# Query chunking of the attention pass: a near-even split of the tail, and the per-chunk weighting of the listed-edge contributions

A Trainium2 kernel in Tile, reviewed for correctness before it was run.

## The reference

~~~python
import numpy as np
import jax
import jax.numpy as jnp
def _softmax(x, axis=-1):
    return jax.nn.softmax(x, axis=axis)
def _gelu(x):
    return jax.nn.gelu(x, approximate=True)
def _silu(x):
    return jax.nn.silu(x)
def _sigmoid(x):
    return jax.nn.sigmoid(x)
def _layernorm(x, axis=-1, eps=1e-5):
    m = jnp.mean(x, axis=axis, keepdims=True)
    v = jnp.var(x, axis=axis, keepdims=True)
    return (x - m) / jnp.sqrt(v + eps)
def _scatter_add(tgt, idx, src, axis=0):
    return tgt.at[idx].add(src)
def _segment_sum(src, seg, n):
    return jax.ops.segment_sum(src, seg, n)
kernel_name = 'mk_adj_preln_d2_adj_128_7e5ce6'
def setup_inputs(seed: int = 0):
    np.random.seed(seed)
    _w = jnp.asarray
    def _rec_inputs():
        import jax
        import jax.numpy as jnp
        _gk = jax.random.key(seed)
        x = -0.000929 + 1 * jax.random.normal(jax.random.fold_in(_gk, 1), (3327, 128), jnp.float32)
        _w = (1.0 + jnp.arange(3327, dtype=jnp.float32)) ** -0.5
        _w = _w / _w.mean()
        _pij = jnp.clip(0.00120228 * _w[:, None] * _w[None, :], 0.0, 1.0)
        _a = jax.random.uniform(jax.random.fold_in(_gk, 2), (3327, 3327)) < _pij
        _a = jnp.logical_or(_a, jnp.eye(3327, dtype=bool))
        _af = _a.astype(jnp.float32)
        _af = _af * jax.random.uniform(jax.random.fold_in(_gk, 3), (3327, 3327), jnp.float32, 0.05, 1)
        adj = _af
        return x, adj
    x, adj = _rec_inputs()
    def _L0_gnn_setup():
        import jax, jax.numpy as jnp
        import numpy as np
        N = 8192
        F = 128
        key = jax.random.key(seed)
        k1, k2, k3 = jax.random.split(key, 3)
        x = jax.random.normal(k1, (N, F), dtype=jnp.float32)
        adj = jax.random.uniform(k2, (N, N), dtype=jnp.float32)
        limit = float(np.sqrt(6.0 / (F + F)))
        weight = jax.random.uniform(k3, (F, F), dtype=jnp.float32, minval=-limit, maxval=limit)
        return {'x': x, 'adj': adj, 'weight': weight}
    _L0_gnn_all = _L0_gnn_setup()
    _L0_gnn_in = {k: v for k, v in _L0_gnn_all.items() if k in ('weight', )}
    del _L0_gnn_all
    def _L1_gnn_setup():
        import jax, jax.numpy as jnp
        import numpy as np
        N = 1024
        D = 128
        H = 8
        key = jax.random.key(seed)
        ks = jax.random.split(key, 7)
        s = (D * H) ** (-0.5)
        return {'x': jax.random.normal(ks[0], (N, D), dtype=jnp.float32), 'spatial_encoding': jax.random.normal(ks[1], (N, N), dtype=jnp.float32), 'edge_encoding': jax.random.normal(ks[2], (N, N), dtype=jnp.float32), 'Wq': jax.random.normal(ks[3], (D * H, D), dtype=jnp.float32) * s, 'Wk': jax.random.normal(ks[4], (D * H, D), dtype=jnp.float32) * s, 'Wv': jax.random.normal(ks[5], (D * H, D), dtype=jnp.float32) * s, 'Wo': jax.random.normal(ks[6], (D, D * H), dtype=jnp.float32) * s}
    _L1_gnn_all = _L1_gnn_setup()
    _L1_gnn_in = {k: v for k, v in _L1_gnn_all.items() if k in ('Wq', 'Wk', 'Wv', 'Wo', )}
    del _L1_gnn_all
    return {
        "x": x,
        "adj": adj,
        "L0_gnn_weight": _L0_gnn_in["weight"],
        "L1_gnn_Wq": _L1_gnn_in["Wq"],
        "L1_gnn_Wk": _L1_gnn_in["Wk"],
        "L1_gnn_Wv": _L1_gnn_in["Wv"],
        "L1_gnn_Wo": _L1_gnn_in["Wo"],
    }
def reference(x, adj, L0_gnn_weight, L1_gnn_Wq, L1_gnn_Wk, L1_gnn_Wv, L1_gnn_Wo):
    import jax
    import jax.numpy as jnp
    def _L0_gnn_ref(x, adj, weight):
        import jax, jax.numpy as jnp
        import numpy as np
        N = 8192
        F = 128
        n = adj.shape[0]
        adj_hat = adj + jnp.eye(n, dtype=adj.dtype)
        deg = jnp.sum(adj_hat, axis=1)
        d_inv_sqrt = (deg + 1e-08) ** (-0.5)
        support = d_inv_sqrt[:, None] * adj_hat * d_inv_sqrt[None, :]
        out = jnp.matmul(jnp.matmul(support, x), weight)
        return jax.nn.relu(out)
    def _L1_gnn_ref(x, spatial_encoding, edge_encoding, Wq, Wk, Wv, Wo):
        import jax, jax.numpy as jnp
        import numpy as np
        N = 1024
        D = 128
        H = 8
        n, d = x.shape
        h = Wq.shape[0] // d
        scale = d ** (-0.5)
        q = (x @ Wq.T).reshape(d, n, h)
        k = (x @ Wk.T).reshape(d, n, h)
        v = (x @ Wv.T).reshape(d, n, h)
        a = jnp.einsum('dnh,dmh->dnm', q, k) * scale
        a = a + spatial_encoding + edge_encoding
        a = jax.nn.softmax(a, axis=2)
        out = jnp.einsum('dnm,dmh->dnh', a, v)
        out = out.reshape(n, h * d)
        return out @ Wo.T
    h = jnp.maximum(_layernorm(x, axis=-1), 0.0)
    x = x + _L0_gnn_ref(h, adj, L0_gnn_weight)
    h = jnp.maximum(_layernorm(x, axis=-1), 0.0)
    x = x + _L1_gnn_ref(h, adj, adj, L1_gnn_Wq, L1_gnn_Wk, L1_gnn_Wv, L1_gnn_Wo)
    return x
_drawn_inputs = setup_inputs
def setup_inputs(seed=0):
    import zlib
    import numpy as np
    out = dict(_drawn_inputs(seed))
    spreads = {}
    factors = {'L1_gnn_Wq': 8.0, 'L1_gnn_Wk': 8.0, 'L1_gnn_Wv': 6.345, 'L1_gnn_Wo': 8.0}
    for name, (base, spread) in spreads.items():
        noise = np.random.default_rng([zlib.crc32(name.encode()), seed]).standard_normal(out[name].shape)
        drawn = base * np.exp(spread * noise) if base else spread * noise
        out[name] = jnp.asarray(drawn.astype(out[name].dtype))
    for name, factor in factors.items():
        out[name] = (out[name] * factor).astype(out[name].dtype)
    return out
~~~

## The kernel before

This version passed the check below.

Parts that the change does not touch are left out, as marked.

~~~python
from contextlib import ExitStack
from functools import partial
import concourse.bass as bass
import concourse.tile as tile
from concourse import mybir
from concourse._compat import with_exitstack
from concourse.masks import make_identity
F32 = mybir.dt.float32
F32R = mybir.dt.float32r
U32 = mybir.dt.uint32
AF = mybir.ActivationFunctionType
ALU = mybir.AluOpType
AX = mybir.AxisListType
PSUM = bass.MemoryType.PSUM
DRAM = bass.MemoryType.DRAM
P = 128
N = 3327
D = 128
H = 8
E = D * H
NT = (N + P - 1) // P
MJ = NT
W = 512
MP = MJ * P
JH = MJ // 2
KQ = MP // 8
GH = 8
C = 16
U = 16
LATE = 6
SEGMENTS = [0, *(4 * k * k for k in range(2, 29)), N]
NS = len(SEGMENTS) - 1
SLOTS = [135, 27, *[20] * 4, *[15] * 6, *[13] * (NT - 12)]
FIRST_SLOT = [sum(SLOTS[:t]) for t in range(NT + 1)]
MODERATE = 20.0
NO_EDGE = -1.0e30
X = H + 2
R = 32
LOWEST = -3.0e38
LN_EPS = 1e-5
DEG_EPS = 1e-8
class Later:
    def __init__(self):
        self.now, self.steps, self.n = 0, [], 0
    def __call__(self, tiles, step):
        self.n += 1
        self.steps.append((self.now + tiles, self.n, step))
    def run(self, upto):
        while found := sorted(x for x in self.steps if x[0] <= upto):
            self.steps.remove(found[0])
# ... lines 51 to 56 left out
def rows_of(t: int) -> int:
    return min(P, N - t * P)
@with_exitstack
def kernel_body(
# ... lines 61 to 71 left out
):
    nc = tc.nc
    const = ctx.enter_context(tc.tile_pool(name="const", bufs=1))
    dram = ctx.enter_context(tc.tile_pool(name="dram", bufs=1, space=DRAM))
    ident = const.tile([P, P], F32, name="ident")
    make_identity(nc, ident)
    eps = const.tile([P, 1], F32, name="eps")
    nc.gpsimd.memset(eps, LN_EPS)
    q_d = dram.tile([D, N * H], F32, name="q_d")
    k_d = dram.tile([D, N * H], F32, name="k_d")
    v_d = dram.tile([D + 4, N * H], F32, name="v_d")
    o_d = dram.tile([D, N, H], F32, name="o_d")
    x1_d = dram.tile([N, D], F32, name="x1_d")
    qt_d = dram.tile([(D + 3) * C, MP], F32, name="qt_d")
    kt_d = dram.tile([(D + 3) * C, MP], F32, name="kt_d")
    zeros_d = dram.tile([2, W], F32, name="zeros_d")
    kn_d = dram.tile([N, E], F32, name="kn_d")
    vn_d = dram.tile([N, E + P], F32, name="vn_d")
    edges_d = dram.tile([N, D + 3, X], F32, name="edges_d")
    few = const.tile([1, 1], mybir.dt.int32, name="few")
    edge_adj = const.tile([P, FIRST_SLOT[-1]], F32, name="edge_adj")
    edge_col = const.tile([P, FIRST_SLOT[-1]], mybir.dt.int32, name="edge_col")
    nc.vector.memset(edge_adj, 0.0)
    def layernorm_relu(pool, h, xt, r):
        stats = pool.tile([P, nc.vector.BN_STATS_DIM], F32, tag="ln_stats", name="ln_stats")
        nc.vector.bn_stats(stats[:r], xt)
        mv = pool.tile([P, nc.vector.BN_AGGR_DIM], F32, tag="ln_mv", name="ln_mv")
        nc.vector.bn_aggr(mv[:r], stats[:r])
        rstd = pool.tile([P, 1], F32, tag="ln_rstd", name="ln_rstd")
        nc.scalar.activation(rstd[:r], mv[:r, 1:2], AF.Sqrt, bias=eps[:r])
        nc.vector.reciprocal(rstd[:r], rstd[:r])
        shift = pool.tile([P, 1], F32, tag="ln_shift", name="ln_shift")
        nc.vector.tensor_scalar(
            shift[:r], mv[:r, 0:1], rstd[:r], -1.0, ALU.mult, ALU.mult
        )
        nc.scalar.activation(h, xt, AF.Relu, bias=shift[:r], scale=rstd[:r])
    def find_edges(pool, t, a, r, unfit, whole, places):
        rounds = 2 if t == 0 else 1
        n = rounds * NS * 8
        value = pool.tile([P, 2, NS, 8], F32, tag="value", name="value")
        at = pool.tile([P, 2, NS, 8], U32, tag="at", name="at")
# ... lines 113 to 124 left out
        column = pool.tile([P, 2 * NS * 8], F32, tag="column", name="column")
# ... lines 126 to 128 left out
        nc.vector.tensor_tensor(
            column[:r, :n], column[:r, :n],
            whole[:r, :rounds].rearrange("p i k x -> p (i k x)"), ALU.add,
        )
        missed = pool.tile([P, 2], F32, tag="missed", name="missed")
# ... lines 134 to 139 left out
        top = pool.tile([P, 8 * turns], F32, tag=f"top{turns}", name="top")
        top_at = pool.tile([P, 8 * turns], U32, tag=f"top_at{turns}", name="top_at")
        listed = value[:r, :rounds].rearrange("p i k x -> p (i k x)")
        for i in range(turns):
            eight = slice(8 * i, 8 * i + 8)
            nc.vector.max(out=top[:r, eight], in_=listed)
            nc.vector.max_index(out=top_at[:r, eight], in_max=top[:r, eight], in_values=listed)
# ... lines 147 to 152 left out
        place = pool.tile([P, 8 * turns], F32, tag=f"place{turns}", name="place")
        nc.vector.tensor_copy(place[:r], top_at[:r])
        of = pool.tile([P, 8 * turns], F32, tag=f"of{turns}", name="of")
        if r < P:
            nc.vector.memset(of, 0.0)
        hit = pool.tile([P, 2 * NS * 8], F32, tag="hit", name="hit")
        for i in range(slots):
            nc.vector.scalar_tensor_tensor(
                hit[:r, :n], places[:r, :n], place[:r, i : i + 1], column[:r, :n],
                op0=ALU.is_equal, op1=ALU.mult, accum_out=of[:r, i : i + 1],
            )
        none = pool.tile([P, 8 * turns], F32, tag=f"none{turns}", name="none")
        nc.vector.memset(none, 8192.0)
        nc.vector.tensor_scalar(
            none[:r], top[:r], 0.0, 8192.0, ALU.is_le, ALU.mult
        )
        nc.vector.tensor_tensor(
            edge_col[:, s0 : s0 + slots], of[:, :slots], none[:, :slots], ALU.add
        )
    with (
        tc.tile_pool(name="l0", bufs=1) as l0,
        tc.tile_pool(name="small", bufs=4) as small,
    ):
        dis = l0.tile([P, NT], F32, name="dis")
        unfit = l0.tile([P, 3, NT], F32, name="unfit")
        nc.vector.memset(unfit, 0.0)
        minus_moderate = l0.tile([P, 1], F32, name="minus_moderate")
        nc.vector.memset(minus_moderate, -MODERATE)
        whole = l0.tile([P, 2, NS, 8], F32, name="whole")
        for k in range(NS):
            nc.vector.memset(whole[:, :, k, :], float(SEGMENTS[k]))
        places_i = l0.tile([P, 2 * NS * 8], mybir.dt.int32, name="places_i")
        nc.gpsimd.iota(places_i, [[1, 2 * NS * 8]], base=0, channel_multiplier=0)
        places = l0.tile([P, 2 * NS * 8], F32, name="places")
        nc.vector.tensor_copy(places, places_i)
        hs = l0.tile([P, NT, D], F32, name="hs")
        x_sb = l0.tile([P, NT, D], F32, name="x_sb")
        w0_sb = l0.tile([D, D], F32, name="w0_sb")
        nc.scalar.dma_start(out=w0_sb, in_=w0)
        wqkv = l0.tile([D, 3, E], F32, name="wqkv")
# ... lines 193 to 199 left out
        with (
            tc.tile_pool(name="adj_rows", bufs=4) as adj_rows,
            tc.tile_pool(name="junk", bufs=1) as junk,
            tc.tile_pool(name="found", bufs=2) as found,
        ):
            for t in range(NT):
                r = rows_of(t)
                a = adj_rows.tile([P, N], F32, tag="a", name="a")
                nc.sync.dma_start(out=a[:r], in_=adj[t * P : t * P + r, :])
                deg = small.tile([P, 1], F32, tag="deg", name="deg")
                by = junk.tile([P, N], F32, tag="by", name="by")
                nc.scalar.activation(by[:r], a[:r], AF.Copy, accum_out=deg[:r])
                nc.scalar.activation(
                    by[:r], a[:r], AF.Relu, bias=minus_moderate[:r],
                    accum_out=unfit[:r, 0, t : t + 1],
                )
                nc.scalar.activation(
                    by[:r], a[:r], AF.Relu, scale=-1.0, accum_out=unfit[:r, 1, t : t + 1]
                )
                find_edges(found, t, a, r, unfit, whole, places)
                nc.vector.tensor_scalar(
                    deg[:r], deg[:r], 1.0, DEG_EPS, ALU.add, ALU.add
                )
                nc.scalar.activation(deg[:r], deg[:r], AF.Sqrt)
                nc.vector.reciprocal(dis[:r, t : t + 1], deg[:r])
                h = small.tile([P, D], F32, tag="h", name="h")
                layernorm_relu(small, h[:r], x_sb[:r, t, :], r)
                nc.vector.tensor_scalar_mul(hs[:r, t, :], h[:r], dis[:r, t : t + 1])
        with (
            tc.tile_pool(name="adj_cols", bufs=2) as adj_cols,
            tc.tile_pool(name="work", bufs=2) as work,
            tc.tile_pool(name="ps_agg", bufs=2, space=PSUM) as ps_agg,
            tc.tile_pool(name="ps_z", bufs=2, space=PSUM) as ps_z,
            tc.tile_pool(name="ps_tr", bufs=2, space=PSUM) as ps_tr,
            tc.tile_pool(name="ps_qkv", bufs=2, space=PSUM) as ps_qkv,
        ):
            ps = ps_tr.tile([D, P], F32, tag="tr", name="tr_unfit")
            peak = small.tile([P, 1], F32, tag="deg", name="peak")
# ... lines 238 to 241 left out
            for n0 in range(0, N, W):
                w = min(W, N - n0)
                at = adj_cols.tile([P, NT, W], F32, tag="at", name="at")
                for t0 in range(0, NT - 1, 5):
                    nc.sync.dma_start(
                        out=at[:, t0 : t0 + 5, :w],
                        in_=adj_t[t0 * P : (t0 + 5) * P, n0 : n0 + w].rearrange(
                            "(t p) n -> p t n", p=P
                        ),
                    )
                nc.sync.dma_start(
                    out=at[: N - full, NT - 1, :w], in_=adj_t[full:, n0 : n0 + w]
                )
                agg = ps_agg.tile([D, W], F32, tag="agg", name="agg")
                for t in range(NT):
# ... lines 257 to 261 left out
                    if t == 0:
                        for c0 in range(0, w, P):
                            own = (n0 + c0) // P
                            ro = rows_of(own)
                            nc.tensor.matmul(
# ... lines 267 to 269 left out
                agg_sb = work.tile([D, W], F32, tag="agg_sb", name="agg_sb")
                nc.vector.tensor_copy(agg_sb[:, :w], agg[:, :w])
                for c0 in range(0, w, P):
                    t = (n0 + c0) // P
                    r = rows_of(t)
                    z = ps_z.tile([P, D], F32, tag="z", name="z")
# ... lines 276 to 278 left out
                    y = work.tile([P, D], F32, tag="y", name="y")
                    nc.scalar.activation(y[:r], z[:r], AF.Relu, scale=dis[:r, t : t + 1])
                    x1 = work.tile([P, D], F32, tag="x1", name="x1")
                    nc.vector.tensor_add(x1[:r], y[:r], x_sb[:r, t, :])
                    nc.scalar.dma_start(out=x1_d[t * P : t * P + r, :], in_=x1[:r])
                    h = work.tile([P, D], F32, tag="h1", name="h1")
                    layernorm_relu(small, h[:r], x1[:r], r)
                    tr = ps_tr.tile([D, P], F32, tag="tr", name="tr")
                    nc.tensor.transpose(tr[:, :r], h[:r], ident[:r, :r])
                    ht = work.tile([D, P], F32, tag="ht", name="ht")
                    nc.scalar.copy(ht[:, :r], tr[:, :r])
                    qkv = work.tile([P, 3, E], F32, tag="qkv", name="qkv")
                    for i, dst in enumerate((q_d, k_d, v_d)):
                        for e0 in range(0, E, 512):
                            ps = ps_qkv.tile([P, 512], F32, tag="ps", name="ps")
# ... lines 294 to 300 left out
                            elif i == 1:
                                nc.vector.tensor_copy(to, ps[:r])
                            else:
                                nc.any.tensor_copy(to, ps[:r])
                        flat = dst[:D].rearrange("a b -> (a b)").rearrange("(r c) -> r c", c=E)
# ... lines 306 to 324 left out
    with (
        tc.tile_pool(name="prep", bufs=2) as prep,
        tc.tile_pool(name="ps_prep", bufs=6, space=PSUM) as ps_prep,
    ):
        none = prep.tile([P, MP], F32, tag="none", name="none")
# ... lines 330 to 337 left out
        for g in range(D // GH):
            for which, src, dst in (("q", q_d, qt_d), ("k", k_d, kt_d)):
                nat = prep.tile([P, GH, MJ, H], F32, tag="nat", name="nat")
                nc.gpsimd.memset(nat[96:P, :, MJ - 1, :], 0.0)
                load_heads(nc.sync, nat, src, g * GH, GH)
                pad = prep.tile([P, MJ, GH, C], F32R, tag="pad", name="pad")
                pad_s = pad.rearrange("p j s h -> p s j h")
                nc.gpsimd.tensor_copy(pad_s[:, :, :, :H], nat)
                nc.vector.tensor_tensor(
                    pad_s[:, :, :, H:], nat, pad_s.bitcast(F32)[:, :, :, :H], ALU.subtract
                )
                heads_t = prep.tile([P, MP], F32R, tag="heads_t", name="heads_t")
                by_tile = heads_t.rearrange("k (p j) -> k j p", j=MJ)
                for j0 in range(0, MJ, 4):
                    nj = min(4, MJ - j0)
                    ps = ps_prep.tile([P, 4, P], F32, tag="ps", name="ps")
                    for j in range(nj):
# ... lines 355 to 359 left out
                    if (j0 // 4) % 2:
                        nc.scalar.copy(by_tile[:, j0 : j0 + nj, :], ps[:, :nj, :])
                    else:
                        nc.vector.tensor_copy(by_tile[:, j0 : j0 + nj, :], ps[:, :nj, :])
                if which == "k":
# ... lines 365 to 369 left out
    def over_edges():
        with (
            tc.tile_pool(name="ps_turn", bufs=2, space=PSUM) as ps_turn,
            tc.tile_pool(name="ps_sum", bufs=1, space=PSUM) as ps_sum,
            ExitStack() as pools,
        ):
            def turned(by_head, src, n0, w, out):
                xs = by_head.tile([P, w * H], F32, tag=f"xs{w}", name="xs")
                nc.sync.dma_start(out=xs, in_=src[:D, n0 * H : (n0 + w) * H])
                xs = xs.rearrange("d (n h) -> d h n", h=H)
                for i in range((w + P - 1) // P):
                    r = min(P, w - i * P)
                    ps = ps_turn.tile([P, H, P], F32, tag="ps", name="ps_turn")
                    for h in range(H):
# ... lines 384 to 387 left out
            with (
                tc.tile_pool(name="by_head", bufs=2) as by_head,
                tc.tile_pool(name="by_node", bufs=6) as by_node,
            ):
                for src, dst, more in ((k_d, kn_d, 0), (v_d, vn_d, P)):
                    for n0 in range(0, N, W):
                        w = min(W, N - n0)
                        rows = []
                        def row(i):
                            rows.append(
                                by_node.tile([P, E + more], F32, tag=f"row{more}", name="row")
                            )
                            if more:
                                nc.gpsimd.memset(rows[-1][:, E:], 1.0)
                            return rows[-1][:, :E]
                        turned(by_head, src, n0, w, row)
                        for i, x in enumerate(rows):
                            r = min(P, w - i * P)
                            nc.scalar.dma_start(
                                out=dst[n0 + i * P : n0 + i * P + r, :], in_=x[:r]
                            )
            gathered = pools.enter_context(tc.tile_pool(name="gathered", bufs=1))
            first = pools.enter_context(tc.tile_pool(name="first", bufs=1))
            edge = pools.enter_context(tc.tile_pool(name="edge", bufs=2))
            kgs = [gathered.tile([P, E], F32, name=f"kg{b}") for b in range(4)]
            vgs = [gathered.tile([P, E + P], F32, name=f"vg{b}") for b in range(4)]
            for tile_ in kgs + vgs:
                nc.gpsimd.memset(tile_, 0.0)
            turn = 0
            for t in range(NT):
                r, slots, s0 = rows_of(t), SLOTS[t], FIRST_SLOT[t]
                a = edge_adj[:, s0 : s0 + slots]
                factor = edge.tile([P, SLOTS[0]], F32, tag="factor", name="factor")
                bias = edge.tile([P, SLOTS[0]], F32, tag="bias", name="bias")
                nc.scalar.activation(factor[:, :slots], a, AF.Exp, scale=-2.0)
                nc.vector.tensor_scalar(
                    factor[:, :slots], factor[:, :slots], -1.0, 1.0, ALU.mult, ALU.add
                )
                nc.vector.tensor_scalar(
                    bias[:, :slots], a, 0.0, NO_EDGE, ALU.is_le, ALU.mult
                )
                nc.vector.tensor_tensor(bias[:, :slots], bias[:, :slots], a, ALU.add)
                qn = edge.tile([P, E], F32, tag="qn", name="qn")
                if r < P:
                    nc.gpsimd.memset(qn, 0.0)
                turned(edge, q_d, t * P, r, lambda i: qn)
                pool = first if t == 0 else edge
                scores = pool.tile(
                    [P, SLOTS[0] if t == 0 else SLOTS[1], D], F32,
                    tag=f"scores{t == 0}", name="scores",
                )
                def gather(buffers, table, s):
                    to = buffers[turn % len(buffers)]
                    nc.gpsimd.indirect_dma_start(
                        to, None, table[:, :],
                        bass.IndirectOffsetOnAxis(
# ... lines 444 to 448 left out
                for s in range(slots):
                    kg = gather(kgs, kn_d, s)
                    turn += 1
                    product = edge.tile([P, E], F32, tag="product", name="product")
                    nc.vector.tensor_tensor(product, kg, qn, ALU.mult)
                    nc.vector.tensor_reduce(
                        scores[:, s, :], product.rearrange("p (h d) -> p d h", h=H),
                        AX.X, ALU.add,
                    )
                    nc.scalar.activation(
                        scores[:, s, :], scores[:, s, :], AF.Identity, bias=bias[:, s : s + 1]
                    )
                found = edge.tile([P, D + 3, X], F32, tag="found", name="found")
                nc.gpsimd.memset(found[:, D:], 0.0)
                most = edge.tile([P, D], F32, tag="most", name="most")
                all_scores = scores[:, :slots]
# ... lines 465 to 468 left out
                nc.vector.tensor_tensor(
                    all_scores, all_scores,
                    most.rearrange("p (o d) -> p o d", o=1).to_broadcast([P, slots, D]),
                    ALU.subtract,
                )
                nc.scalar.activation(all_scores, all_scores, AF.Exp, scale=2.0)
                sums = ps_sum.tile([P, 3, 512], F32, tag="sums", name="sums")
                for s in range(slots):
                    vg = gather(vgs, vn_d, s)
                    turn += 1
                    part = edge.tile([P, E + P], F32, tag="part", name="part")
                    nc.vector.scalar_tensor_tensor(
                        part.rearrange("p (x d) -> p x d", d=D),
                        vg.rearrange("p (x d) -> p x d", d=D),
                        factor[:, s : s + 1],
                        scores[:, s : s + 1, :].to_broadcast([P, H + 1, D]),
                        op0=ALU.mult, op1=ALU.mult,
                    )
                    for b in range(3):
# ... lines 488 to 500 left out
    def attention(turn, sparse):
        with (
            tc.tile_pool(name="fixed", bufs=1) as fixed,
            tc.tile_pool(name="weights", bufs=14) as weights,
            tc.tile_pool(name="small", bufs=2) as small,
            tc.tile_pool(name="ps_s", bufs=2, space=PSUM) as ps_s,
            tc.tile_pool(name="ps_t", bufs=3, space=PSUM) as ps_t,
            tc.tile_pool(name="ps_o", bufs=1, space=PSUM) as ps_o,
        ):
            if not sparse:
                adj_r = [fixed.tile([P, MP], F32, name=f"adj_r{i}") for i in range(4)]
                adj_k = fixed.tile([P, 2, JH, W], F32, name="adj_k")
                sink = fixed.tile([P, 2, KQ], F32, name="sink")
                for i in range(4):
                    nc.gpsimd.memset(adj_r[i][:, N:], LOWEST)
            qs = [fixed.tile([P, W], F32R, name=f"q{b}") for b in range(4)]
            ks = [fixed.tile([P, MP // 2], F32R, name=f"k{b}") for b in range(4)]
            nats = [fixed.tile([P, 2, JH, H], F32, name=f"nat{b}") for b in range(4)]
            vs = [fixed.tile([P, 2, JH, R], F32, name=f"v{b}") for b in range(2)]
            hopes = [fixed.tile([P, 4, X], F32, name=f"hope{b}") for b in range(8)]
            tops = [fixed.tile([P, 4, 5], F32, name=f"top{b}") for b in range(4)]
            negs = [fixed.tile([P, 4], F32, name=f"neg{b}") for b in range(4)]
            halves = fixed.tile([P, 4, 2], F32R, name="halves")
# ... lines 524 to 530 left out
            for b in range(2):
                nc.gpsimd.memset(vs[b], 0.0)
                nc.gpsimd.memset(vs[b][:, :, :, H : H + 1], 1.0)
            for b in range(4):
                nc.vector.memset(tops[b], LOWEST)
                nc.vector.memset(negs[b], 0.0)
            for b in range(8):
                nc.vector.memset(hopes[b], 0.0)
            def load(d, b, n0, w):
                q = qt_d[bass.ds(d * C, C), n0 : n0 + w]
                k = kt_d[bass.ds(d * C, C), :]
                v = v_d[bass.ds(d, 2), :].rearrange("s x -> (s x)")
                to_q, to_k = qs[b % 4].bitcast(F32), ks[b % 4].bitcast(F32)
                if sparse:
                    for i in range(0, (w + P - 1) // P, 1 if w % P else w // P):
                        r = min(P, w - i * P)
                        n = 1 if w % P else w // P
                        nc.sync.dma_start(
                            out=hopes[b][:r, i : i + n, :],
                            in_=edges_d[
                                n0 + i * P : n0 + (i + n - 1) * P + r, bass.ds(d, 1), :
                            ].rearrange("(i p) o x -> p (i o) x", i=n),
                        )
                for c in range(2):
                    lo, keys = 64 * c, slice(c * MP // 2, (c + 1) * MP // 2)
                    for at, rows in (
                        (0, q), (C, q[H:]), (C + H, q[:H]), (2 * C, zeros_d[:, :w]),
# ... lines 558 to 569 left out
            def maxima(b, w):
                subs = [(i, min(P, w - i * P)) for i in range((w + P - 1) // P)]
                top, neg, q_to, k_by = tops[b % 4], negs[b % 4], qs[b % 4], ks[b % 4]
                def quarter(i, r, g, behind=1):
                    ps = ps_s.tile([P, 2, 512], F32, tag="ps", name="ps")
                    keys = slice(g * KQ, (g + 1) * KQ)
                    for c in (1 - behind, behind):
                        rows = slice(64 * c, 64 * c + 64)
                        nc.tensor.matmul(
                            ps[:r, c, :KQ],
# ... lines 580 to 583 left out
                    if sparse:
                        if i == 0 and g == 0:
                            nc.gpsimd.tensor_copy(top[:, :, 4], hopes[b][:, :, 0])
                        nc.vector.tensor_reduce(
                            top[:r, i, g : g + 1], ps[:r, :, :KQ], AX.XY, ALU.max
                        )
                    else:
                        nc.vector.tensor_tensor_reduce(
                            out=sink[:r],
                            in0=ps[:r, :, :KQ],
                            in1=adj_r[i][:r].rearrange("p (c k) -> p c k", c=2)[:, :, keys],
                            op0=ALU.add,
                            op1=ALU.max,
                            scale=1.0,
                            scalar=LOWEST,
                            accum_out=top[:r, i, g : g + 1],
                        )
                    if g == 3:
                        nc.vector.tensor_reduce(
                            neg[:r, i : i + 1], top[:r, i], AX.X, ALU.max, negate=True
                        )
                def halve():
                    upper, lower = halves[:, :, 0], halves[:, :, 1]
                    nc.gpsimd.tensor_copy(upper, neg)
                    nc.gpsimd.tensor_tensor(lower, neg, upper.bitcast(F32), ALU.subtract)
                def place():
                    ps = ps_s.tile([P, 2, 512], F32, tag="ps", name="pt_max")
                    for i, r in subs:
                        nc.tensor.transpose(
                            ps[:2, 0, i * P : i * P + r],
# ... lines 614 to 621 left out
                return [
                    *[partial(quarter, i, r, g) for i, r in subs for g in range(4)],
                    halve,
                    place,
                ]
            def attend(d, b, n0, w, others):
                subs = [(i, min(P, w - i * P)) for i in range((w + P - 1) // P)]
                even = w + w % 2
                vb = vs[b % 2]
                nc.gpsimd.tensor_copy(vb[:, :, :, :H], nats[b % 4])
                es, po = {}, []
                def weight(t):
                    c, j = t % 2, t // 2
                    m = P if t < MJ - 1 else P - 1
                    rows = slice(64 * c, 64 * c + 64)
                    ps = ps_t.tile([P, W], F32, tag="pt", name="pt")
                    nc.tensor.matmul(
# ... lines 639 to 643 left out
                    e = weights.tile([P, W], F32, tag="e", name="e")
                    if sparse:
                        nc.scalar.activation(e[:m, :w], ps[:m, :w], AF.Exp, scale=2.0)
                    else:
                        a = adj_k[:m, c, j, :w]
                        nc.vector.tensor_tensor(e[:m, :w], ps[:m, :w], a, ALU.add)
                        later(
                            2,
                            lambda: nc.scalar.activation(
                                e[:m, :w], e[:m, :w], AF.Exp, scale=2.0
                            ),
                        )
                    es[t] = e
                def products(ts):
                    if not po:
                        po.append(ps_o.tile([P, W], F32, tag="po", name="po"))
                    for t in ts:
                        m = P if t < MJ - 1 else P - 1
                        g = t % 4
                        nc.tensor.matmul(
                            po[0][g * R : (g + 1) * R, :w], vb[:m, t % 2, t // 2, :],
                            es.pop(t)[:m, :w],
                            start=(t < 4), stop=(t + 4 >= MJ),
                        )
                def evacuate():
                    ot = small.tile([P, W], F32, tag="ot", name="ot")
                    nc.scalar.copy(ot[:, :w], po[0][:, :w])
                    if sparse:
                        edges_weigh()
                    later(2, lambda: fold_up(ot))
                def fold_up(ot):
                    ps = ps_s.tile([P, 2, 512], F32, tag="ps", name="pt_out")
                    pt = ps[:, 0].rearrange("p (i g x) -> p i x g", i=4, g=4)
                    for i, r in subs:
                        nc.tensor.transpose(
                            ps[:r, 0, i * P : (i + 1) * P], ot[:, i * P : i * P + r], ident
                        )
                    later(1, lambda: divide(pt))
                def edges_weigh():
                    hope = hopes[b]
                    by = small.tile([P, 4], F32, tag="by", name="by")
                    nc.gpsimd.tensor_tensor(by, hope[:, :, 0], negs[b % 4], ALU.add)
                    nc.scalar.activation(by, by, AF.Exp, scale=2.0)
                    nc.gpsimd.tensor_tensor(
                        hope[:, :, 1:], hope[:, :, 1:],
                        by.rearrange("p (i o) -> p i o", o=1).to_broadcast([P, 4, X - 1]),
                        ALU.mult,
                    )
                def divide(pt):
                    both = small.tile([P, 4, H + 1], F32, tag="both", name="both")
                    inv = small.tile([P, 4, 1], F32, tag="inv", name="inv")
                    o = small.tile([P, 4, H], F32, tag="o", name="o")
                    for i, r in subs if w % P else [(slice(0, len(subs)), P)]:
                        i = i if isinstance(i, slice) else slice(i, i + 1)
                        n = i.stop - i.start
                        nc.vector.tensor_reduce(both[:r, i], pt[:r, i, : H + 1], AX.X, ALU.add)
                        if sparse:
                            nc.gpsimd.tensor_tensor(
                                both[:r, i], both[:r, i], hopes[b][:r, i, 1:], ALU.add
                            )
                        nc.vector.reciprocal(inv[:r, i], both[:r, i, H : H + 1])
                        nc.vector.tensor_tensor(
                            o[:r, i], both[:r, i, :H], inv[:r, i].to_broadcast([r, n, H]), ALU.mult
                        )
                        lo = n0 + i.start * P
                        nc.sync.dma_start(
                            out=o_d[bass.ds(d, 1), lo : lo + (n - 1) * P + r, :].rearrange(
                                "o (i p) h -> p (o i) h", i=n
                            ),
                            in_=o[:r, i],
                        )
                for t in range(MJ):
                    weight(t)
                    for step, of_scores in others.get(t, ()):
                        step(behind=t % 2) if of_scores else step()
                    if t % 4 == 3 or t == MJ - 1:
                        later(LATE, lambda ts=range(t - t % 4, t + 1): products(ts))
                    later.tile_done()
                later(LATE, evacuate)
            for n0 in range(0, N, W):
                w = min(W, N - n0)
                for d in range(3):
                    load(d, d, n0, w)
                if not sparse:
                    for i in range((w + P - 1) // P):
                        r = min(P, w - i * P)
                        nc.scalar.dma_start(
                            out=adj_r[i][:r, :N], in_=adj[n0 + i * P : n0 + i * P + r, :]
                        )
                    for c in range(2):
                        at = adj_t[c * MP // 2 : min(N, (c + 1) * MP // 2), n0 : n0 + w]
                        whole = P if c == 0 else 112
                        nc.scalar.dma_start(
                            out=adj_k[:whole, c, :, :w],
                            in_=at[: whole * JH].rearrange("(p j) n -> p j n", j=JH),
                        )
                        if c:
                            nc.scalar.dma_start(
                                out=adj_k[whole : P - 1, c, :, :w],
                                in_=at[whole * JH : (P - 1) * JH].rearrange(
                                    "(p j) n -> p j n", j=JH
                                ),
                            )
                            nc.scalar.dma_start(
                                out=adj_k[P - 1 : P, c, : JH - 1, :w],
                                in_=at[(P - 1) * JH :].rearrange("(p j) n -> p j n", p=1),
                            )
                nb = 8 if sparse else 4
                steps = [maxima(b, w) for b in range(nb)]
                ahead = (len(steps[0]) - 2) * 3 // 8
                with tc.manual_schedule():
                    for step in steps[0] + steps[1][:ahead]:
                        step()
                    later.rest()
                with tc.For_i(0, D, turn) as d, tc.manual_schedule():
                    for u in range(turn):
                        load(d + u + 3, (u + 3) % nb, n0, w)
                        rest, more = steps[(u + 1) % nb][ahead:], steps[(u + 2) % nb][:ahead]
                        place, halve, others = rest.pop(), rest.pop(), {}
                        for i, step in enumerate(rest + more):
                            t = MJ * i // len(rest + more)
                            others.setdefault(t, []).append((step, True))
                            if i == len(rest) - 1:
                                others.setdefault(t + 2, []).append((halve, False))
                                others.setdefault(t + 5, []).append((place, False))
                        attend(d + u, u % nb, n0, w, others)
                    later.rest()
    flag = nc.values_load(
# ... lines 772 to 780 left out
    with (
        tc.tile_pool(name="last", bufs=3) as last_pool,
        tc.tile_pool(name="wo", bufs=1) as wo_pool,
        tc.tile_pool(name="ps_lt", bufs=2, space=PSUM) as ps_lt,
        tc.tile_pool(name="ps_l", bufs=2, space=PSUM) as ps_l,
    ):
        wo_sb = wo_pool.tile([P, H, D], F32, name="wo_sb")
        nc.scalar.dma_start(out=wo_sb, in_=wo_t.rearrange("(c p) f -> p c f", p=P))
        o_rows = o_d.rearrange("a n h -> (a n h)").rearrange("(r c) -> r c", c=E)
        for t in range(NT):
            r = rows_of(t)
            o = last_pool.tile([P, E], F32, tag="o_rows", name="o_rows")
            nc.sync.dma_start(out=o[:r], in_=o_rows[t * P : t * P + r, :])
            pt = ps_lt.tile([P, H, P], F32, tag="pt", name="pt_last")
# ... lines 795 to 798 left out
            ot = last_pool.tile([P, H, P], F32, tag="ot_last", name="ot_last")
            nc.vector.tensor_copy(ot[:, : H // 2, :r], pt[:, : H // 2, :r])
            nc.scalar.copy(ot[:, H // 2 :, :r], pt[:, H // 2 :, :r])
            po = ps_l.tile([P, D], F32, tag="po_last", name="po_last")
# ... lines 803 to 806 left out
            y = last_pool.tile([P, D], F32, tag="y_last", name="y_last")
            x1 = last_pool.tile([P, D], F32, tag="x1_last", name="x1_last")
# ... lines 809 to 811 left out
def kernel(x, adj, L0_gnn_weight, L1_gnn_Wq, L1_gnn_Wk, L1_gnn_Wv, L1_gnn_Wo):
# ... lines 813 to 829 left out
    for name, a in ins.items():
        arrays[f"in_{name}_dram"] = a
        args[name] = nc.dram_tensor(
            f"in_{name}_dram", a.shape, mybir.dt.from_np(a.dtype), kind="ExternalInput"
        ).ap()
    args["out"] = nc.dram_tensor("out_dram", (N, D), F32, kind="ExternalOutput").ap()
# ... lines 836 to 840 left out
~~~

## The change

The attention pass walks the 3327 queries in chunks of 512, which left a last chunk of 255. The change replaces that walk with an explicit list, `CHUNKS`: five chunks of 512, then 384 and 383, so that the tail is shared by two chunks of similar width. Because a chunk may now fill three of the four column groups, `edges_weigh` is narrowed to the groups and rows that the chunk really loaded. It uses the same grouping that `divide` already uses: one instruction for a chunk of whole tiles, one per sub-tile otherwise.

~~~diff
--- before.py
+++ after.py
@@ -20,8 +20,9 @@
 E = D * H
 NT = (N + P - 1) // P
 MJ = NT
 W = 512
+CHUNKS = [*((i * W, W) for i in range(5)), (5 * W, 384), (5 * W + 384, 383)]
 MP = MJ * P
 JH = MJ // 2
 KQ = MP // 8
 GH = 8
@@ -679,17 +680,21 @@
                             ps[:r, 0, i * P : (i + 1) * P], ot[:, i * P : i * P + r], ident
                         )
                     later(1, lambda: divide(pt))
                 def edges_weigh():
-                    hope = hopes[b]
+                    hope, neg = hopes[b], negs[b % 4]
                     by = small.tile([P, 4], F32, tag="by", name="by")
-                    nc.gpsimd.tensor_tensor(by, hope[:, :, 0], negs[b % 4], ALU.add)
-                    nc.scalar.activation(by, by, AF.Exp, scale=2.0)
-                    nc.gpsimd.tensor_tensor(
-                        hope[:, :, 1:], hope[:, :, 1:],
-                        by.rearrange("p (i o) -> p i o", o=1).to_broadcast([P, 4, X - 1]),
-                        ALU.mult,
-                    )
+                    for i, r in subs if w % P else [(slice(0, len(subs)), P)]:
+                        i = i if isinstance(i, slice) else slice(i, i + 1)
+                        nc.gpsimd.tensor_tensor(by[:r, i], hope[:r, i, 0], neg[:r, i], ALU.add)
+                        nc.scalar.activation(by[:r, i], by[:r, i], AF.Exp, scale=2.0)
+                        nc.gpsimd.tensor_tensor(
+                            hope[:r, i, 1:], hope[:r, i, 1:],
+                            by[:r, i].rearrange("p (i o) -> p i o", o=1).to_broadcast(
+                                [r, i.stop - i.start, X - 1]
+                            ),
+                            ALU.mult,
+                        )
                 def divide(pt):
                     both = small.tile([P, 4, H + 1], F32, tag="both", name="both")
                     inv = small.tile([P, 4, 1], F32, tag="inv", name="inv")
                     o = small.tile([P, 4, H], F32, tag="o", name="o")
@@ -719,10 +724,9 @@
                     if t % 4 == 3 or t == MJ - 1:
                         later(LATE, lambda ts=range(t - t % 4, t + 1): products(ts))
                     later.tile_done()
                 later(LATE, evacuate)
-            for n0 in range(0, N, W):
-                w = min(W, N - n0)
+            for n0, w in CHUNKS:
                 for d in range(3):
                     load(d, d, n0, w)
                 if not sparse:
                     for i in range((w + P - 1) // P):
~~~

## The check

The check is the build for the chip, then a run in the instruction-level simulator with its race detector on. The run must end, and the outputs must be finite and agree with the reference within bounds. The ways it can end:

A. it passes
B. a data race: two accesses to the same memory (SBUF, PSUM or DRAM) that nothing orders, a PSUM bank conflict among them
C. a semaphore race: a wait that different increments can meet, or an increment or clear that is not ordered with a wait and can change what the wait sees
D. deadlock or hang: instructions wait on each other for ever, whether the build finds the cycle, the simulator stops, or the run times out
E. NaN or inf turns up in an output or on the way
F. wrong values: finite, but they differ from the reference by more than the check allows
G. a read of memory that was never written or still holds another tile's data, or an access out of bounds
H. the build refuses the kernel: no space, an operand or instruction that the hardware rules do not allow, or a check of the builder such as low-precision accumulation
I. the chip stops the program with an error

## The review, before the run

**Coverage.** The chunk starts are 0, 512, 1024, 1536, 2048, 2560 and 2944. The last ends at 2944 + 383 = 3327 = N, with no gap or overlap. `qt_d` has MP = 3328 columns, and `edges_d` and `o_d` have N rows, so no slice runs out of bounds. Other passes keep `range(0, N, W)` and, the constant `ident` apart, share only whole DRAM tables with this one.

**Width 384.** `subs` has three entries of 128. In `load`, `range(0, 3, 3)` gives one DMA with n = 3 and r = 128. It reads 2·128 + 128 = 384 rows, which `"(i p) o x -> p (i o) x"` splits exactly. In `divide`, `slice(0, 3)` reads only the three blocks of `pt` that `fold_up` transposed. The store covers 384 rows from `n0`.

**Width 383.** The rows are 128, 128 and 127, one instruction each. The last store ends at 2944 + 256 + 127 = 3327. An odd width and r = 127 already occurred with the old 255 chunk. `even` becomes 384; the extra column 383 of `qs` was written by earlier chunks and is finite.

**`edges_weigh`.** `by[:r, i]`, `hope[:r, i, 0]` and `neg[:r, i]` are all [r, n]. The broadcast is [r, n, 1] to [r, n, X-1], matching `hope[:r, i, 1:]`. `by` is fresh each time, but only the written slice is read. `subs`, `w` and `b` are locals of `attend`, so the deferred call sees the right values. For 383 the chain is GpSimd add, ScalarE exp, GpSimd multiply, three times. Each waits only on earlier work, so no cycle forms.

**Stale columns.** Three instructions still touch whole tiles: `top[:, :, 4]` from `hopes[b][:, :, 0]`, and the two in `halve` over `neg`. The unloaded group 3, and row 127 of group 2 in the last chunk, hold finite data from earlier chunks or the memsets. `neg` is reduced only for `[:r, i]`, and `place` writes only the `subs` columns. The narrowed multiply no longer scales stale weights repeatedly, which closes an overflow path.

**Step placement.** With three sub-tiles there are 12 quarters and `ahead` = 4. That leaves eight in `rest` and four in `more`, at t = 0, 2, 4, 6, 8, 10, 13, 15, 17, 19, 21, 23. The last of `rest` falls at t = 15, `halve` at 17 and `place` at 20, all below MJ = 26. At t = 17 `halve` is appended before the next head's quarter, and its `neg` is already complete. `place` precedes the next `attend`.

**PSUM slots.** `ps_s` holds two tiles of two banks, `ps_t` three banks and `ps_o` one, eight in all. `fold_up` runs after t = 8 of the next head and `divide` after t = 9. Between them at most one quarter falls: none here, and one with width 512, at t = 9 (26·6 // 16). Its reader follows at once, so two slots suffice. The `ps_t` and `weights` traffic does not depend on width.

**Buffer reuse.** Eight `hopes` and four `negs` outlast the deferral. Head u is weighed and divided in the first ten tiles of head u+1, while loads run three heads ahead. `later.rest()` empties the queue inside each loop body, so nothing deferred crosses a chunk. Tile supplies the semaphores.

**Space and numerics.** No new tiles; the quarter count per head stays 5·16 + 12 + 12 = 104. Each query's softmax is independent, so regrouping queries does not alter the mathematics.

**Least trusted.** The place is the mix of narrowed work in `edges_weigh` with whole-tile work in `quarter` and `halve`, plus the parts of `place` and `weight` that are left out. A width assumption there would have to hold for 512 and 255 yet break for 384 or 383, and nothing visible suggests one.

A 89%, B 2%, C 1%, D 2%, E 1%, F 2%, G 1%, H 2%, I 0%.
Forecast: A.

## The result

The version passed the check. It also gave the right result on a Trainium2 chip.

## An earlier try

An earlier version of this change produced NaN or inf:

~~~text
NonfiniteError: hope4_16011 has 7 nonfinite elements, 0.15190972222222224%
~~~

From that version to this one:

~~~diff
--- before.py
+++ after.py
@@ -675,27 +675,31 @@
                 def fold_up(ot):
                     ps = ps_s.tile([P, 2, 512], F32, tag="ps", name="pt_out")
                     pt = ps[:, 0].rearrange("p (i g x) -> p i x g", i=4, g=4)
                     for i, r in subs:
                         nc.tensor.transpose(
                             ps[:r, 0, i * P : (i + 1) * P], ot[:, i * P : i * P + r], ident
                         )
                     later(1, lambda: divide(pt))
                 def edges_weigh():
-                    hope = hopes[b]
+                    hope, neg = hopes[b], negs[b % 4]
                     by = small.tile([P, 4], F32, tag="by", name="by")
-                    nc.gpsimd.tensor_tensor(by, hope[:, :, 0], negs[b % 4], ALU.add)
-                    nc.scalar.activation(by, by, AF.Exp, scale=2.0)
-                    nc.gpsimd.tensor_tensor(
-                        hope[:, :, 1:], hope[:, :, 1:],
-                        by.rearrange("p (i o) -> p i o", o=1).to_broadcast([P, 4, X - 1]),
-                        ALU.mult,
-                    )
+                    for i, r in subs if w % P else [(slice(0, len(subs)), P)]:
+                        i = i if isinstance(i, slice) else slice(i, i + 1)
+                        nc.gpsimd.tensor_tensor(by[:r, i], hope[:r, i, 0], neg[:r, i], ALU.add)
+                        nc.scalar.activation(by[:r, i], by[:r, i], AF.Exp, scale=2.0)
+                        nc.gpsimd.tensor_tensor(
+                            hope[:r, i, 1:], hope[:r, i, 1:],
+                            by[:r, i].rearrange("p (i o) -> p i o", o=1).to_broadcast(
+                                [r, i.stop - i.start, X - 1]
+                            ),
+                            ALU.mult,
+                        )
                 def divide(pt):
                     both = small.tile([P, 4, H + 1], F32, tag="both", name="both")
                     inv = small.tile([P, 4, 1], F32, tag="inv", name="inv")
                     o = small.tile([P, 4, H], F32, tag="o", name="o")
                     for i, r in subs if w % P else [(slice(0, len(subs)), P)]:
                         i = i if isinstance(i, slice) else slice(i, i + 1)
                         n = i.stop - i.start
                         nc.vector.tensor_reduce(both[:r, i], pt[:r, i, : H + 1], AX.X, ALU.add)
                         if sparse:
~~~

## Which parts matter

Each of these was run through the same check:

- the change without its part at lines 683 to 691 (from `hope = hopes[b]`) of the kernel before: produced NaN or inf ("NonfiniteError: hope4_16011 has 7 nonfinite elements, 0.15190972222222224%")
- the change without its part at lines 723 to 724 (from `for n0 in range(0, N, W):`) of the kernel before: passed the check

## Why

**The risky place is the in-place multiply in `edges_weigh`.** The runs with a part left out narrow it to that function. `CHUNKS` with the old whole-tile `edges_weigh` gave "NonfiniteError: hope4_16011 has 7 nonfinite elements, 0.15190972222222224%". The narrowed `edges_weigh` with the old loop passed, and so did both together. So the new chunk list needs the narrowing, while the narrowing stands without the list.

**The size points at the instruction.** Seven elements at that percentage means 4608 in all, which is 128·4·9, the shape of the old `hope[:, :, 1:]` with X = 10. A load by DMA would cover X columns, not nine. The name is `hope4`, not `by`, so the product went nonfinite and not the exponential.

**Why a product can run away.** In a chunk of 384 or 383, `subs` has three entries, so `load` does not refresh column group 3 of `hopes`, and `quarter` does not reduce `neg` there. The old code still formed `by` over all four groups and multiplied `hope[:, :, 1:]` in place. Column 0 of that group and its `neg` both stay fixed, so `by` is the same factor f at each use. Each of the eight `hopes` serves 128/8 = 16 heads per chunk, taking `turn` as a multiple of 8. The stale weights thus collect f 16 times in the 384 chunk and 16 more in the 383 chunk. An entry near 1 passes the fp32 limit after 32 uses once the exponent of f exceeds about 2.8; 16 uses need about 5.5.

**Why f may exceed 1.** Normally `neg` is minus a maximum that includes `hope[:, :, 0]`, through `top[:, :, 4]`, so f is at most 1. Some stale entries lose that pairing, because there are eight `hopes` and four `negs`. Counting heads in the last 512 chunk, `hopes[4]` last received head 124, while group 3 of `negs[0]` was last reduced for the padding head 128. Nothing then makes the first plus the second at most zero. This fits the name `hope4`, but the padding's scores lie in lines left out.

**Why the version holds.** With `for i, r in subs if w % P else [(slice(0, len(subs)), P)]:` every multiplied element was loaded for this head, and its `neg` was reduced for this head. Each is scaled once per load by a factor of at most about 1. `divide` uses the same grouping, so it reads exactly what was scaled. On this account the nonfinite values of the earlier try sat where `divide` does not read, so the outputs may have been right; the check also objects to nonfinite values on the way.

**A nearby slip.** Using `slice(0, len(subs))` with P rows for width 383 as well would rescale row 127 of group 2, which the 384 chunk was the last to load, 16 more times. Not run.

**The rest.** The whole-tile reads in `quarter` and `halve` touch only column 0 and `neg`, which are never rescaled. The step placement for 12 quarters holds as the review counted, the two `ps_s` slots suffice, and the pass agrees.

**Not settled.** The old walk also rescaled stale groups, 16 times in its 255 chunk, and passed. Its stale rows came from the chunk at 2560, not 2048, so the repeat count and the data both changed. No run separates them, and the values of f are not shown.

## On a chip

The version also gave the right result on a Trainium2 chip, so the question a simulator pass leaves here was answered for these inputs. The Trainium skill's "ScalarE: Activation LUTs" says the hardware exponential is a table of cubics, measured up to 165 ULP off. Nothing shown says how other inputs would behave.

## The review in hindsight

The forecast was right. The step that decided it is "The narrowed multiply no longer scales stale weights repeatedly, which closes an overflow path." The run without the narrowing supports that path: the nonfinite elements are in an operand with exactly as many elements as the old multiply's `hope[:, :, 1:]`. The check that the whole-tile accesses left in `quarter` and `halve` see only finite stale data was also needed, and it holds.

One real flaw is that the overflow path got a single sentence, without numbers and without being marked as the part on which the new chunk list depends. Counting 16 uses of each `hopes` buffer per chunk, over two consecutive narrow chunks, would have shown why the two halves of the change belong together. It would also have shown that the kernel before carried the same hazard in its 255 chunk. The paragraph on the place of least trust named the mix of narrowed and whole-tile work, and did not go on to ask what pairs `hope[:, :, 0]` with `neg` when eight buffers meet four.

## What to carry to other kernels

When a loop's chunk widths change, list every in-place update that covers a whole tile and ask what the part not reloaded collects over all trips. A scaling that is harmless once per load can overflow when it repeats on stale data, and this check rejects nonfinite values on the way even if only the repeated scaling itself reads that data. Limit in-place updates to the rows and groups that were loaded, with the same grouping as the reader. Check also that a bound such as "exponent at most zero" still holds when its two operands rotate through different numbers of buffers.
